# A change to a kernel

A Trainium2 kernel in raw Bass for eight cores. Each change is traced through the code before it is run; then its result is given, and at the end why.

## The inputs

From the reference program:

~~~python
kernel_name = 'mk_seq_preln_d1_jaxref_r8_b2f98b'
_drawn_inputs = setup_inputs
def setup_inputs(seed: int=0):
    np.random.seed(seed)
    _w = jnp.asarray
    def _L0_attn_setup():
        import jax, jax.numpy as jnp
        import numpy as np
        N_HEADS = 32
        ROPE_THETA = 10000.0
        def _rope_cos_sin(sl, head_dim, dtype):
            inv_freq = 1.0 / ROPE_THETA ** (jnp.arange(0, head_dim, 2, dtype=jnp.float32) / head_dim)
            pos = jnp.arange(sl, dtype=jnp.float32)
            freqs = pos[:, None] * inv_freq[None, :]
            emb = jnp.concatenate([freqs, freqs], axis=-1)
            return (jnp.cos(emb).astype(dtype), jnp.sin(emb).astype(dtype))
        def _rotate_half(x):
            h = x.shape[-1] // 2
            return jnp.concatenate([-x[..., h:], x[..., :h]], axis=-1)
        key = jax.random.key(seed)
        ks = jax.random.split(key, 5)
        bs, sl, hs = (2, 256, 512)
        scale = hs ** (-0.5)
        return {'hidden_states': jax.random.normal(ks[0], (bs, sl, hs), jnp.float32), 'wq': jax.random.normal(ks[1], (hs, hs), jnp.float32) * scale, 'wk': jax.random.normal(ks[2], (hs, hs), jnp.float32) * scale, 'wv': jax.random.normal(ks[3], (hs, hs), jnp.float32) * scale, 'wo': jax.random.normal(ks[4], (hs, hs), jnp.float32) * scale}
    _L0_attn_in = _L0_attn_setup()
    def _L0_ffn_setup():
        import jax, jax.numpy as jnp
        import numpy as np
        import math
        B, S, IN, OUT = (4, 256, 512, 512)
        E, R, K = (8, 64, 128)
        SCALE = 64.0 / 64.0
        MULTIPLIER = 1.0
        key = jax.random.key(seed)
        ks = jax.random.split(key, 6)
        return {'x': jax.random.normal(ks[0], (B, S, IN), jnp.float32), 'W_org': jax.random.normal(ks[1], (OUT, IN), jnp.float32) * 0.02, 'lora_down': jax.random.normal(ks[2], (E, IN, R), jnp.float32) * 0.02, 'lora_up': jax.random.normal(ks[3], (E, R, OUT), jnp.float32) * 0.02, 'lora_keys': jax.random.normal(ks[4], (E, K), jnp.float32), 'Wq': jax.random.normal(ks[5], (K, IN), jnp.float32) * 0.02}
    _L0_ffn_in = _L0_ffn_setup()
    _d = {'L0_attn_hidden_states': _L0_attn_in['hidden_states'], 'L0_attn_wq': _L0_attn_in['wq'], 'L0_attn_wk': _L0_attn_in['wk'], 'L0_attn_wv': _L0_attn_in['wv'], 'L0_attn_wo': _L0_attn_in['wo'], 'L0_ffn_W_org': _L0_ffn_in['W_org'], 'L0_ffn_lora_down': _L0_ffn_in['lora_down'], 'L0_ffn_lora_up': _L0_ffn_in['lora_up'], 'L0_ffn_lora_keys': _L0_ffn_in['lora_keys'], 'L0_ffn_Wq': _L0_ffn_in['Wq']}
    _x0 = _d['L0_attn_hidden_states']
    _d['L0_attn_hidden_states'] = jax.random.normal(jax.random.fold_in(jax.random.key(seed), 1), (2, 1024, 512), dtype=_x0.dtype)
    del _x0
    return _d
def setup_inputs(seed=0):
    import zlib
    import numpy as np
    out = dict(_drawn_inputs(seed))
    spreads = {}
    factors = {'L0_ffn_lora_keys': 23.6, 'L0_ffn_Wq': 27.221}
    for name, (base, spread) in spreads.items():
        noise = np.random.default_rng([zlib.crc32(name.encode()), seed]).standard_normal(out[name].shape)
        drawn = base * np.exp(spread * noise) if base else spread * noise
        out[name] = jnp.asarray(drawn.astype(out[name].dtype))
    for name, factor in factors.items():
        out[name] = (out[name] * factor).astype(out[name].dtype)
    return out
~~~

## The kernel

This version passes the check below. Parts that the changes do not touch are left out, as marked.

~~~python
from contextlib import ExitStack
import concourse.bass as bass
from concourse import mybir
ALU = mybir.AluOpType
ACT = mybir.ActivationFunctionType
AX = mybir.AxisListType
F32 = mybir.dt.float32
F32R = mybir.dt.float32r
BF16 = mybir.dt.bfloat16
P = 128
CORES = 8
HEADS = 32
THETA = 10000.0
EPS = 1e-5
EXPERTS, RANK, KEY = 8, 64, 128
EARLY_BLOCKS = {1: [(0, 0)], 2: [(0, 1)], 3: [(1, 0)], 4: [(1, 1)], 9: [(0, 2)], 10: [(1, 2)], 11: [(2, 0), (2, 1)]}
DMA = 16
# ... lines 18 to 20 left out
class Sizes:
    def __init__(s, seq, dim):
        s.S, s.D = seq, dim
        s.HD = dim // HEADS
        s.HALF = s.HD // 2
        s.DC = dim // P
        s.CT = 512
        s.NC = seq // s.CT
        s.TT = s.CT // P
# ... lines 30 to 35 left out
        s.ER = EXPERTS * RANK // P
# ... lines 37 to 41 left out
def exact_product(pe, out, a_hi, a_lo, b_hi, b_lo, first, last, **how):
    pe.matmul(out, a_hi, b_hi, start=first, stop=False, **how)
    pe.matmul(out, a_hi, b_lo, start=False, stop=False, **how)
    return pe.matmul(out, a_lo, b_hi, start=False, stop=last, **how)
NEWTON_STEPS = 4
def rsqrt_newton(dve, small, s_step, base, s_sqrt, roots):
# ... lines 48 to 53 left out
    dve.scalar_tensor_tensor(out=t, in0=t, scalar=0.25, in1=h, op0=ALU.mult, op1=ALU.add).then_inc(s_step, 1)
# ... lines 55 to 57 left out
class Stacks:
    def __init__(s, nc, z, sb, sem):
        s.z = z
        s.q = [sb(f"q_stack{n}", [P, z.NC, z.GH, z.CT], BF16) for n in range(2)]
        s.k = [sb(f"k_stack{n}", [P, z.NC, z.GH, z.CT], BF16) for n in range(2)]
# ... lines 63 to 65 left out
        s.parts = {n: nc.dram_tensor(f"{n}_parts", [z.NC * z.G, 3, 2, z.HALF, z.GH, z.CT], BF16,
                                     kind="Internal").ap() for n in "qk"}
    def third(s, sb):
        z = s.z
        s.q.append(sb("q_stack2", [P, z.NC, z.GH, z.CT], BF16))
        s.k.append(sb("k_stack2", [P, z.NC, z.GH, z.CT], BF16))
    def load(s, sp, g, tc):
# ... lines 73 to 75 left out
        for part, n in Q_RUNS:
            sp.dma_start(s.q[par][row:row + z.HD * n, tc].rearrange("p h t -> p (h t)"),
                         own_q[z.HD * part:z.HD * (part + n)]).then_inc(s.s_loaded[par][tc], DMA)
            row += z.HD * n
        row = 0
        for part, times in K_PARTS:
            src = own_k[z.HD * part:z.HD * (part + 1)].rearrange("(a p) t -> a p t", a=1)
            sp.dma_start(s.k[par][row:row + z.HD * times, tc].rearrange("p h t -> p (h t)"),
                         src.broadcast_to([times, z.HD, z.GH * z.CT])).then_inc(s.s_loaded[par][tc], DMA)
            row += z.HD * times
    def loaded(s, eng, g, tc):
        eng.wait_ge(s.s_loaded[g % RING][tc], DMA * STACK_LOADS * (g // RING + 1))
class RowMax:
    AHEAD = 11
    SPREAD = [0, 4, 7, 10, 12, 17, 21, 25, 29, 33, 36, 38, 40]
    def __init__(s, nc, z, c, stacks, sb, sem):
# ... lines 92 to 102 left out
        def tiles(qc):
            for qt in range(z.TT):
                for kc in range(qc + 1):
                    width = z.CT if kc < qc else (qt + 1) * P
                    n = z.CT // width
# ... lines 108 to 122 left out
        s.before = s.turn_at[0, z.NC - 1] + 1
# ... lines 124 to 132 left out
    def fill(s, pe, banks, lo, hi):
        z = s.z
        for k in range(lo, hi):
# ... lines 136 to 146 left out
            for j in range(heads):
                mm = pe.matmul(bank[:, j * width:(j + 1) * width], s.stacks.q[par][0:z.ROWS, qc, h0 + j, qt * P:(qt + 1) * P],
                               s.stacks.k[par][0:z.ROWS, kc, h0 + j, 0:width],
                               start=(j == 0), stop=(kc < qc), skip_group_check=True)
            if kc == qc:
                last_keys = bank[:, 0:heads * width].rearrange("p (h k) -> p h k", h=heads)[:, :, width - P:]
                after = s.c["causal"][:, :].rearrange("p (a k) -> p a k", a=1).broadcast_to([P, heads, P])
                mm = pe.matmul(last_keys, s.c["ident_b"][:, :], after, start=False, stop=True, skip_group_check=True)
            mm.then_inc(s.s_item, 1)
# ... lines 156 to 163 left out
    def take(s, dve, banks, lo, hi):
        z = s.z
        for k in range(lo, hi):
# ... lines 167 to 169 left out
            if kind == "turn":
                wait(dve, s.s_rows[what], DMA * g)
# ... lines 172 to 189 left out
    def load_rows(s, act, g, qc):
        act.wait_ge(s.s_taken, s.turn_at[g, qc] + 1)
        act.dma_start(s.stacks.q[g % RING][s.z.ROWS:s.z.ROWS + MP, qc], s.rows[qc][:, :]).then_inc(s.s_rows[qc], DMA)
class Values:
# ... lines 194 to 199 left out
    def copy(s, pool, g, chunk):
        z = s.z
        to = s.group[g % 2][:, chunk * z.TT:(chunk + 1) * z.TT, :, 0:z.HD]
        pool.tensor_copy(to.rearrange("p t h f -> p (t h) f"),
                         s.all[:, chunk, g].rearrange("p t (h f) -> p (t h) f", f=z.HD)).then_inc(s.s_group, 1)
    def residual(s):
        return s.all[:, :, :, :, :].rearrange("p c g t f -> p (c g t f)").rearrange("p (n d) -> p n d", n=s.z.KT)
class Finish:
    def __init__(s, nc, z, c, sb, sem):
        s.z, s.c = z, c
        s.LAST = z.G // 2 - 1
        s.raw = sb("out_raw", [P, z.NC, z.CT], F32)
# ... lines 212 to 235 left out
    def rows_out(s, sp, g):
        sp.wait_ge(s.s_raw, s.z.NC * (g + 1))
        sp.dma_start(s.bounce[g].rearrange("h r t -> (h r) t"),
                     s.raw[:, :, :].rearrange("p c t -> p (c t)")).then_inc(s.s_bounce, DMA)
    def sums_in(s, sp, g):
        z = s.z
        sp.wait_ge(s.s_bounce, DMA * (g + 1))
        wait(sp, s.s_back, DMA * g)
        sp.dma_start(s.sums[:, :], s.bounce[g][:, z.HD].rearrange("h (x y) -> h x y", x=P // z.GH)).then_inc(s.s_sums, DMA)
    def rows_in(s, sp, g):
        z, half = s.z, 64 * (g % 2)
        sp.wait_ge(s.s_bounce, DMA * (g + 1))
        wait(sp, s.s_div, g // 2)
        sp.dma_start(s.num[half:half + 64, :], s.bounce[g][:, 0:z.HD]).then_inc(s.s_num, DMA)
    def invert(s, dve, g):
        dve.wait_ge(s.s_sums, DMA * (g + 1))
        dve.reciprocal(s.sums[:, :], s.sums[:, :]).then_inc(s.s_inv, 1)
    def inverse_out(s, sp, g):
        sp.wait_ge(s.s_inv, g + 1)
        sp.dma_start(s.inverse[g].rearrange("h (x y) -> h x y", x=P // s.z.GH), s.sums[:, :]).then_inc(s.s_back, DMA)
    def inverse_in(s, sp, g):
        z, half = s.z, 64 * (g % 2)
        sp.wait_ge(s.s_back, DMA * (g + 1))
        one = s.inverse[g:g + 1].rearrange("a h t -> h a t").broadcast_to([z.GH, z.HD, z.S])
        sp.dma_start(s.inv[half:half + 64, :], one).then_inc(s.s_spread, DMA)
    def divide(s, eng, pair):
        eng.wait_ge(s.s_num, DMA * (2 * pair + 2))
        eng.wait_ge(s.s_spread, DMA * (2 * pair + 2))
        wait(eng, s.s_lo, pair)
        eng.tensor_tensor(s.attn[:, :], s.num[:, :], s.inv[:, :], ALU.mult).then_inc(s.s_div, 1)
    def upper(s, eng, copy, pair):
        eng.wait_ge(s.s_div, pair + 1)
        copy(s.hi[:, pair, :], s.attn[:, :]).then_inc(s.s_hi, 1)
# ... lines 269 to 271 left out
    def divide_first(s, dve):
        dve.wait_ge(s.s_num, DMA * (s.z.G - 1))
        dve.wait_ge(s.s_spread, DMA * (s.z.G - 1))
# ... lines 275 to 283 left out
    def turn_last(s, pe, chunk, bank):
        z = s.z
        pe.wait_ge(s.s_raw, z.NC * (z.G - 1) + chunk + 1)
        for t in range(z.TT):
            mm = pe.transpose(bank[:, t * P:(t + 1) * P], s.raw[:, chunk, t * P:(t + 1) * P], s.c["ident"][:, :])
        mm.then_inc(s.s_turned, 1)
# ... lines 290 to 299 left out
    def turn_back(s, pe, chunk, bank):
        pe.wait_ge(s.s_last, chunk + 1)
        for t in range(s.z.TT):
            mm = pe.matmul(bank[64:, t * P:(t + 1) * P], s.attn_last[:, t].rearrange("p h f -> p (h f)"), s.c["ident"][:, :],
                           start=True, stop=True)
        mm.then_inc(s.s_rows, 1)
    def cols(s, chunk):
        return slice(chunk * s.z.CT, (chunk + 1) * s.z.CT)
    def upper_last(s, eng, copy, chunk, bank):
        eng.wait_ge(s.s_rows, chunk + 1)
        copy(s.hi[64:, s.LAST, s.cols(chunk)], bank[64:, :]).then_inc(s.s_hi, 1)
    def lower_last(s, dve, chunk, bank):
        cols = s.cols(chunk)
        dve.wait_ge(s.s_hi, s.LAST + chunk + 2)
        dve.tensor_tensor(s.lo[64:, s.LAST, cols], bank[64:, :], s.hi[64:, s.LAST, cols].bitcast(F32),
                          ALU.subtract).then_inc(s.s_lo, 1)
def project_tile(pe, z, c, finish, bank, n, blocks):
    cols = slice(n * P, (n + 1) * P)
    for k in blocks:
        pe.wait_ge(finish.s_lo, k + 1 + (n // z.TT + 1 if k == finish.LAST else 0))
        mm = exact_product(pe, bank, finish.hi[:, k, cols], finish.lo[:, k, cols], c["wo_hi"][:, k], c["wo_lo"][:, k],
                           k == 0, k == finish.LAST, skip_group_check=True)
    return mm
def layer_kernel(nc, z, x, w_in, rope, w_o, w_org, down_t, up, keys_t, wq, out):
    with ExitStack() as keep:
        def sb(name, shape, dt):
            return keep.enter_context(nc.sbuf_tensor(name, shape, dt))
        def sem(name):
            return keep.enter_context(nc.semaphore(name))
        c = {
            "ident": sb("ident", [P, P], F32),
# ... lines 331 to 340 left out
        for name, blocks, width in (("wo", z.DC, z.D), ("down", z.ER, z.D), ("w_org", 1, z.D), ("up", z.ER, P),
                                    ("wq", 1, z.D), ("keys", 1, EXPERTS)):
            c[name] = sb(name, [P, blocks, width], F32)
        for name in ("wo", "down"):
# ... lines 345 to 348 left out
        pairs = [keep.enter_context(nc.psum_tensor(f"bank_pair{n}", [P, 2, z.CT], F32)) for n in range(2)]
        singles = [keep.enter_context(nc.psum_tensor(f"bank{n}", [P, z.CT], F32)) for n in range(4, 8)]
        attention_phase(nc, z, c, x, (w_o, down_t, w_org, up, wq, keys_t), stacks, row_max, values, finish, pairs, singles)
        banks = [pair[:, n] for pair in pairs for n in range(2)] + [bank[:, :] for bank in singles]
        ffn_phase(nc, z, c, values, finish, banks, out)
def project_phase(nc, z, c, x, w_in, rope, stacks, row_max, values):
    NU = z.NU
    QKC = 2 * z.D
    with ExitStack() as ctx:
        def sb(name, shape, dt):
            return ctx.enter_context(nc.sbuf_tensor(name, shape, dt))
        def sem(name):
            return ctx.enter_context(nc.semaphore(name))
# ... lines 362 to 364 left out
        parts = [sb(f"parts{n}", [P, 3, 2, z.CT], BF16) for n in range(2)]
# ... lines 366 to 368 left out
        xhi = sb("xhi", [P, z.NC, z.DC, z.CT], F32R)
        xlo = sb("xlo", [P, z.NC, z.DC, z.CT], F32R)
        table = sb("table", [P, z.NC, 2, z.CT], F32)
        prod = sb("prod", [P, 2, 4, z.CT], F32)
        rot = sb("rot", [P, 2, 2, z.CT], F32)
        rest = wraw[0][:, 0:2 * z.CT].rearrange("p (e t) -> p e t", e=2)
# ... lines 375 to 378 left out
        pu = ctx.enter_context(nc.psum_tensor("pu", [P, 2, 2, z.CT], F32))
        pv = ctx.enter_context(nc.psum_tensor("pv", [P, z.D], F32))
        spare = ctx.enter_context(nc.psum_tensor("spare_bank", [P, z.CT], F32))
# ... lines 382 to 406 left out
        SECTIONS = [slice(n * z.D, (n + 1) * z.D) for n in range(3)]
# ... lines 408 to 418 left out
        def store_part(eng, i, p, part):
# ... lines 420 to 422 left out
            for half in range(2):
                dst = to[g:g + z.GH, part, half].rearrange("g e h t -> g (e h) t")
                eng.dma_start(dst, parts[n % 3][:, part, half, :]).then_inc(s_put[n % 3], DMA)
        @block.sync
        def _(sp):
            def load_x(i):
                wait(sp, s_xn, z.TT * i)
                for t in range(z.TT):
                    row = i * z.CT + t * P
                    sp.dma_start(xin[:, t, :], x[row:row + P, :]).then_inc(s_x[t], DMA)
# ... lines 433 to 438 left out
            def load_first_stacks(g, tc):
# ... lines 440 to 442 left out
                for n in first:
                    sp.wait_ge(s_put[n % 3], 6 * DMA * (n // 3 + 1))
                stacks.load(sp, g, tc)
            load_x(0)
            for n, cols in enumerate(SECTIONS):
                for k in range(z.DC):
                    sp.dma_start(wraw[k][:, cols], w_in[k * P:(k + 1) * P, cols]).then_inc(s_wraw[n], DMA)
                if n < z.NC:
                    sp.dma_start(table[:, n], rope[n]).then_inc(s_table[n], DMA)
# ... lines 452 to 462 left out
            for n in range(NU * z.NC - 3, NU * z.NC):
                sp.wait_ge(s_put[n % 3], 6 * DMA * (n // 3 + 1))
        def split_rest(eng, n, k):
            cols = SECTIONS[n]
            eng.wait_ge(s_whi, n * z.DC + k + 1)
            eng.tensor_tensor(wlo[:, k, cols], wraw[k][:, cols], whi[:, k, cols].bitcast(F32), ALU.subtract).then_inc(s_wlo[n], 1)
# ... lines 469 to 476 left out
        def _(pool):
            pool.memset(c["ident"][:, :], 0.0).then_inc(s_setup, 1)
# ... lines 479 to 481 left out
            for m in (c["ident"], c["ident_b"]):
# ... lines 483 to 486 left out
            def rotate(i):
                for u in range(NU):
# ... lines 489 to 495 left out
                    pool.tensor_tensor(ro[:, 1], pr[:, 2], pr[:, 3], ALU.add).then_inc(s_rot, 1)
# ... lines 497 to 523 left out
            for chunk in range(z.NC):
                pool.wait_ge(s_vout, z.TT * (chunk + 1))
                values.copy(pool, 0, chunk)
        @block.scalar
        def _(act):
# ... lines 529 to 531 left out
            def upper(i, t):
                act.wait_ge(s_tr, z.TT * i + t + 1)
                act.copy(x_tile(xhi, i, t), turned(i, t)).then_inc(s_xhi, 1)
            def part1(i, u):
                n = NU * i + u
                wait(act, s_put[n % 3], 6 * DMA * (n // 3))
# ... lines 538 to 541 left out
                act.copy(parts[n % 3][:, 0], rot[:, n % 2]).then_inc(s_p1, 1)
            def part2(i, u):
                act.wait_ge(s_rest, NU * i + u + 1)
                act.copy(parts[(NU * i + u) % 3][:, 1], rest[:, :, :]).then_inc(s_p2, 1)
# ... lines 546 to 548 left out
            def store_v(n):
                act.wait_ge(s_v, n + 1)
                act.copy(values.all[:, n // z.TT, :, n % z.TT, :], v_bank(n).rearrange("p (g f) -> p g f", g=z.G)).then_inc(s_vout, 1)
            def whole_hi(n, blocks=range(z.DC)):
                act.wait_ge(s_wraw[n], DMA * z.DC)
                for k in blocks:
                    act.copy(whi[:, k, SECTIONS[n]], wraw[k][:, SECTIONS[n]]).then_inc(s_whi, 1)
# ... lines 556 to 583 left out
        def _(dve):
            def ln_stats(i):
                base = LN_STEPS * i
                for t in range(z.TT):
                    dve.wait_ge(s_x[t], DMA * (i + 1))
# ... lines 589 to 595 left out
                dve.tensor_scalar(small[:, 0], mv[:, :, 1], EPS, None, ALU.add).then_inc(s_ln, 1)
# ... lines 597 to 617 left out
            def units(i, first=0):
                dve.wait_ge(s_table[i], DMA)
# ... lines 620 to 639 left out
            dve.wait_ge(s_table[0], DMA)
# ... lines 641 to 647 left out
        def _(pe):
            pe.wait_ge(c["s_const"], 3)
            def transpose(i, t):
                pe.wait_ge(s_xn, z.TT * i + t + 1)
                wait(pe, s_xlo, i * (z.TT + t - 1))
                for k in range(z.DC):
                    mm = pe.transpose(turned(i, t)[:, k, :], xn[:, t, k * P:(k + 1) * P], c["ident"][:, :])
                mm.then_inc(s_tr, 1)
            def first_half_unit(out, col):
# ... lines 657 to 663 left out
                for k in range(z.DC):
                    mm = pe.matmul(out, whi[:, k, col], xlo[:, 0, k], start=False, stop=(k == z.DC - 1))
                return mm
            def unit(i, p):
                n, u = NU * i + p, ORDER[i][p]
                wait(pe, s_prod, 2 * n - 2)
                for half in range(2):
                    col = slice(u * 2 * P + half * P, u * 2 * P + (half + 1) * P)
                    if n == 0 and half == 0:
                        mm = first_half_unit(pu[:, 0, 0, :], col)
                        continue
                    for k in range(z.DC):
                        if i == 0 and half == 0 and u % z.SG == 0:
                            pe.wait_ge(s_wlo[u // z.SG], k + 1)
                        mm = exact_product(pe, pu[:, p % 2, half, :], whi[:, k, col], wlo[:, k, col],
                                           xhi[:, i, k], xlo[:, i, k], k == 0, k == z.DC - 1)
                mm.then_inc(s_unit, 1)
            def project_v(n, k):
# ... lines 682 to 688 left out
                mm = exact_product(pe, v_bank(n), x_tile(xhi, i, t)[:, k], x_tile(xlo, i, t)[:, k],
                                   whi[:, k, QKC:], wlo[:, k, QKC:], k == 0, k == z.DC - 1)
                if k == z.DC - 1:
                    mm.then_inc(s_v, 1)
# ... lines 693 to 716 left out
def attention_phase(nc, z, c, x, weights, stacks, row_max, values, finish, st, singles):
# ... lines 718 to 721 left out
    WEIGHTS = ("wo", "down", "w_org", "up", "wq", "keys")
# ... lines 723 to 725 left out
    with ExitStack() as ctx:
        def sb(name, shape, dt):
            return ctx.enter_context(nc.sbuf_tensor(name, shape, dt))
        def sem(name):
            return ctx.enter_context(nc.semaphore(name))
        qs, ks = stacks.q, stacks.k
        probs = [sb(f"probs{n}", [P, z.GH, z.CT], F32) for n in range(RING)]
# ... lines 733 to 742 left out
        pieces = [(n, k) for n in ("wo", "down") for k in range(z.DC)]
# ... lines 744 to 746 left out
        def evacuate(eng, copy, g, qc):
            eng.wait_ge(s_pv, NS * g + (z.TT if qc == 0 else NS))
            wait(eng, finish.s_bounce, DMA * g)
            copy(finish.raw[:, qc, :], po[:, :]).then_inc(finish.s_raw, 1)
        @block.sync
        def _(sp):
# ... lines 753 to 756 left out
            def load_residual():
                sp.wait_ge(values.s_group, z.NC * z.G)
                sp.dma_start(values.residual(), x.rearrange("(t p) d -> p t d", p=P)).then_inc(c["s_residual"], DMA)
            for g in range(z.G):
# ... lines 761 to 764 left out
                if g == 0:
                    sp.wait_ge(row_max.s_rows[1], DMA)
                    for name, src in zip(WEIGHTS, weights):
                        sp.dma_start(c[name][:, :, :], src.rearrange("(a p) n -> p a n", p=P)).then_inc(c["s_weights"], DMA)
# ... lines 769 to 787 left out
        def _(pool):
# ... lines 789 to 799 left out
            for g in range(z.G):
                pair = (g - 4) // 2
                for step in range(NS):
                    if step in MASKED:
                        mask(g, step)
                    if step == 3 and g + 1 < z.G:
                        wait(pool, s_pv, NS * g)
                        for chunk in range(z.NC):
                            values.copy(pool, g + 1, chunk)
# ... lines 809 to 816 left out
        def _(act):
            def exps(g, step, pair):
                n = NS * g + step
                w = z.CT - q0(step)
# ... lines 821 to 824 left out
            for g in range(z.G):
                pair = (g - 4) // 2
                for step in range(NS):
                    if step == z.TT + LAG and g < z.G - 1:
                        evacuate(act, act.copy, g, 0)
                    exps(g, step, 0)
                    if step == LAG and 0 < g < z.G - 1:
                        evacuate(act, act.copy, g - 1, 1)
# ... lines 833 to 835 left out
                    if step == 5 and g % 2 == 0 and 0 <= pair < PAIRS_AHEAD:
                        finish.upper(act, act.copy, pair)
                    if step == 3 and g in SPLIT:
                        act.wait_ge(c["s_weights"], DMA * len(WEIGHTS))
                        for name, k in SPLIT[g]:
                            act.copy(c[name + "_hi"][:, k], c[name][:, k]).then_inc(s_hi, 1)
            evacuate(act, act.copy, z.G - 1, 1)
# ... lines 843 to 862 left out
        def _(pe):
            def scores(g, step, pair):
                n = NS * g + step
                qc, kb = STEPS[step]
                if kb == 0 and pair == 0:
                    pe.wait_ge(row_max.s_rows[qc], DMA * (g + 1))
                wait(pe, s_exp, 2 * n + pair - 1)
                for h in (2 * pair, 2 * pair + 1):
                    mm = pe.matmul(st[pair][:, h % 2, 0:z.CT - q0(step)],
                                   ks[g % RING][0:z.ROWS + MP, kb // z.TT, h, kb % z.TT * P:(kb % z.TT + 1) * P],
                                   qs[g % RING][0:z.ROWS + MP, qc, h, q0(step):], start=True, stop=True)
                mm.then_inc(s_qk, 1)
            def weigh(g, step):
# ... lines 876 to 884 left out
                for h in range(z.GH):
                    mm = pe.matmul(po[32 * h:32 * h + 32, q0(step):], vg[g % 2][:, kb, h, :],
                                   probs[step % RING][:, h, 0:z.CT - q0(step)],
                                   start=(kb == 0), stop=(kb == z.TT * (qc + 1) - 1))
                mm.then_inc(s_pv, 1)
# ... lines 890 to 893 left out
                    finish.turn_back(pe, 0, turned)
                for n, k in EARLY_BLOCKS.get(step, ()):
                    if k == 0:
                        pe.wait_ge(row_max.s_taken, len(row_max.items))
                        if early[n] is turned:
                            pe.wait_ge(finish.s_lo, finish.LAST + 2)
                    project_tile(pe, z, c, finish, early[n][:, :], n, [k])
            pe.wait_ge(values.s_ones, 2)
            pe.wait_ge(stacks.s_ones, 2)
            for g in range(z.G):
                for step in range(NS):
                    lo, hi = row_max.slot(g, step)
                    a, d = lo + (hi - lo + 3) // 4, hi - (hi - lo) // 4
                    if g == 2 and step == 0:
                        pe.wait_ge(stacks.s_ones, 3)
                    scores(g, step, 0)
                    row_max.fill(pe, max_banks, lo, a)
                    scores(g, step, 1)
                    row_max.fill(pe, max_banks, a, d)
                    if step >= LAG:
                        weigh(g, step - LAG)
                    elif g > 0:
                        weigh(g - 1, NS - LAG + step)
                    row_max.fill(pe, max_banks, d, hi)
                    if g == z.G - 1:
                        fill_up(step)
            for step in range(NS - LAG, NS):
                weigh(z.G - 1, step)
def ffn_phase(nc, z, c, values, finish, bank, out):
    ER = z.ER
    NT = z.KT
    BT = z.TT
    BATCHES = [range(0, BT), range(BT, BT + 2), range(BT + 2, NT)]
    LATE = NT - 2
    HALVES = [slice(n * z.CT, (n + 1) * z.CT) for n in range(z.NC)]
    with ExitStack() as ctx:
        def sb(name, shape, dt):
            return ctx.enter_context(nc.sbuf_tensor(name, shape, dt))
        def sem(name):
            return ctx.enter_context(nc.semaphore(name))
        def halves(name, shape):
            return sb(name + "_hi", shape, F32R), sb(name + "_lo", shape, F32R)
        res = values.residual()
        up_hi, up_lo = halves("up_scaled", [P, ER, P])
        wf_hi, wf_lo = halves("w_ffn", [P, z.DC, P])
        xt_hi, xt_lo = halves("x2t", [P, z.DC, z.S])
        xn, ot, w_t = c["wo"], c["down"][:, 0:z.NC, :], c["down"][:, z.NC, :]
        stats = sb("stats2", [P, NT, 6], F32)
        mv = sb("mv2", [P, NT, 2], F32)
        small = sb("small2", [P, 4, NT], F32)
        tile_sums = sb("tile_sums", [P, z.DC, LATE + 1], F32)
        total = sb("token_sums", [P, z.DC], F32)
        gate_w = sb("gate_weights", [P, z.DC, EXPERTS], F32)
        neg_max = sb("neg_max", [1, 1], F32)
        exps = sb("gate_exps", [1, EXPERTS + 1], F32)
        ones = sb("ones", [P, P], F32)
        ones_column = ones[:, 0:1]
        inverse = sb("gate_inverse", [P, 1], F32)
        coeff = sb("coeff", [P, ER], F32)
        py = [bank[n] for n in (7, 5, 6, 4, 2, 3, 0, 1)]
        turned = bank[0]
        turns = [bank[n].rearrange("p (k t) -> p k t", k=z.DC) for n in (5, 6, 4, 7)]
        pm = bank[7][:, 0:z.DC * EXPERTS]
        pout = bank[2:4]
        psum, scores, spread = bank[1][:, P:P + z.DC], bank[1][0:1, P + 8:P + 8 + EXPERTS], bank[1][:, P + 16:P + 17 + EXPERTS]
        pd = bank[0]
        pw = [bank[n][:, 0:P] for n in (1, 5, 6, 7)]
        s_ones = sem("ones_set")
        s_y = sem("attn_projected")
        s_res = sem("residual_added")
        s_ln = sem("ln2_steps")
        s_sqrt = sem("sqrt2_ready")
        s_xn = sem("xn2_ready")
        s_tr = sem("transposed2")
        s_xhi = sem("x2t_hi_ready")
        s_xlo = sem("x2t_lo_ready")
        s_part = sem("tile_summed")
        s_gate = sem("gate_pe")
        s_gv = sem("gate_vector")
        s_ge = sem("gate_exp")
# ... lines 974 to 990 stand in the diff
        def batch(q, b):
            return small[:, q, BATCHES[b][0]:BATCHES[b][-1] + 1]
        def row_tile(n):
# ... lines 994 to 1003 stand in the diff
        @block.scalar
        def _(act):
            def root(b):
                act.wait_ge(s_ln, LN_STEPS * b + 3)
                act.activation(batch(1, b), batch(0, b), ACT.Sqrt, scale=0.25).then_inc(s_sqrt, 1)
            def keep(n):
                act.wait_ge(s_tr, n + 1)
                act.copy(tile(xt_hi, n), turns[n % BT]).then_inc(s_xhi, 1)
            def sum_tokens(n):
                for k in range(z.DC):
                    ins = act.activation(tile(xt_lo, n)[:, k], turns[n % BT][:, k], ACT.Copy, accum_out=tile_sums[:, k, n:n + 1])
                ins.then_inc(s_part, 1)
            finish.upper_last(act, act.copy, 1, turned)
            root(0)
            for n in range(NT - 1):
                keep(n)
                if n in ROOT_AFTER:
                    root(ROOT_AFTER[n])
                if n < LATE:
                    sum_tokens(n)
                if n == LATE - 1:
                    act.wait_ge(s_ones, 1)
                    act.activation(neg_max[:, :], ones[0:1, 0:1], ACT.Exp).then_inc(s_ge, 1)
            act.wait_ge(s_gv, 4)
            act.activation(exps[:, 0:EXPERTS], scores, ACT.Exp, bias=neg_max[:, :],
                           accum_out=exps[:, EXPERTS:]).then_inc(s_ge, 1)
            keep(NT - 1)
# ... lines 1031 to 1041 stand in the diff
                dve.wait_ge(s_y, n + 1)
                dve.tensor_tensor(row_tile(n), py[n], row_tile(n), ALU.add).then_inc(s_res, 1)
                dve.wait_ge(s_res, n + 1)
                ins = dve.bn_stats(stats[:, n, :], row_tile(n))
                if any(n == tiles[-1] for tiles in BATCHES):
                    ins.then_inc(s_ln, 1)
            def variance(b):
                dve.wait_ge(s_ln, LN_STEPS * b + 1)
                for n in BATCHES[b]:
                    ins = dve.bn_aggr(mv[:, n, :], stats[:, n, :])
                ins.then_inc(s_ln, 1)
                dve.wait_ge(s_ln, LN_STEPS * b + 2)
                dve.tensor_scalar(batch(0, b), mv[:, BATCHES[b][0]:BATCHES[b][-1] + 1, 1], EPS, None, ALU.add).then_inc(s_ln, 1)
            def inverse_deviation(b):
                rsqrt_newton(dve, [batch(q, b) for q in range(4)], s_ln, LN_STEPS * b + 3, s_sqrt, b + 1)
            def normalize(n):
                wait(dve, s_tr, n - BT + 1)
                dve.tensor_scalar(xn[:, n % BT, :], row_tile(n), mv[:, n, 0:1], small[:, 3, n:n + 1],
                                  ALU.subtract, ALU.mult).then_inc(s_xn, 1)
            def lower(n):
                dve.wait_ge(s_xhi, n + 1)
                if n < LATE:
                    dve.wait_ge(s_part, n + 1)
                dve.tensor_tensor(tile(xt_lo, n), turns[n % BT], tile(xt_hi, n).bitcast(F32),
                                  ALU.subtract).then_inc(s_xlo, 1)
            finish.divide_last(dve, 1, turned)
            dve.wait_ge(c["s_residual"], DMA)
            finish.lower_last(dve, 1, turned)
            add(0)
            for n in range(1, BT):
                add(n)
            dve.wait_ge(s_gate, 1)
            dve.tensor_scalar(gate_w[:, :, :].rearrange("p k e -> p (k e)"), pm, KEY ** -0.5 / z.S, None,
                              ALU.mult).then_inc(s_gv, 1)
            variance(0)
            inverse_deviation(0)
            for n in range(BT):
                normalize(n)
            add(BT)
            add(BT + 1)
            variance(1)
            lower(0)
            inverse_deviation(1)
            normalize(BT)
            normalize(BT + 1)
            lower(1)
            add(BT + 2)
            add(BT + 3)
            variance(2)
            lower(2)
            inverse_deviation(2)
            for n in range(LATE, NT):
                normalize(n)
            for n in range(3, LATE):
                lower(n)
            dve.wait_ge(s_gate, 2)
            dve.tensor_copy(tile_sums[:, :, LATE], psum).then_inc(s_gv, 1)
            dve.wait_ge(s_gv, 2)
            dve.wait_ge(s_part, LATE)
            dve.reduce_sum(total[:, :], tile_sums[:, :, :], AX.X).then_inc(s_gv, 1)
            dve.wait_ge(s_gate, 3)
            dve.wait_ge(s_ge, 1)
            dve.reduce_max(neg_max[:, :], scores, AX.X, negate=True).then_inc(s_gv, 1)
            dve.wait_ge(s_gate, 4)
            dve.reciprocal(inverse[:, :], spread[:, EXPERTS:]).then_inc(s_gv, 1)
            dve.wait_ge(s_gv, 5)
            for half in range(2):
                rows = slice(RANK * half, RANK * (half + 1))
                dve.tensor_scalar(coeff[rows, :], spread[rows, 0:EXPERTS].rearrange("p (k r) -> p k r", r=2)[:, :, half],
                                  inverse[rows, :], None, ALU.mult).then_inc(s_gv, 1)
            dve.wait_ge(s_gv, 7)
            for k in range(ER):
                dve.wait_ge(s_uhi, k + 1)
                dve.scalar_tensor_tensor(out=up_lo[:, k], in0=c["up"][:, k], scalar=coeff[:, k:k + 1],
                                         in1=up_hi[:, k].bitcast(F32), op0=ALU.mult, op1=ALU.subtract).then_inc(s_ulo, 1)
# ... lines 1117 to 1130 stand in the diff
            def project(n):
                early = [k for blocks in EARLY_BLOCKS.values() for tile, k in blocks if tile == n]
                blocks = range(len(early), z.DC)
                project_tile(pe, z, c, finish, py[n], n, blocks).then_inc(s_y, 1)
            def transpose(n):
                pe.wait_ge(s_xn, n + 1)
                wait(pe, s_xlo, n - BT + 1)
                for k in range(z.DC):
                    mm = pe.transpose(turns[n % BT][:, k, :], xn[:, n % BT, k * P:(k + 1) * P], c["ident"][:, :])
                mm.then_inc(s_tr, 1)
            def turn_residual(n):
                chunk, at = n // z.TT, n % z.TT * P
                pe.wait_ge(s_res, max(n, BT + 1) + 1)
                pe.matmul(pout[chunk][:, at:at + P], row_tile(n)[:, 0:P], c["ident"][:, :],
                          start=(at == 0), stop=False, skip_group_check=True)
            finish.turn_last(pe, 1, turned)
            project(0)
            finish.turn_back(pe, 1, turned)
            for n in range(1, BT):
                project(n)
            pe.wait_ge(s_ones, 1)
            pe.wait_ge(s_res, 1)
            for k in range(z.DC):
                mm = pe.matmul(pm[:, k * EXPERTS:(k + 1) * EXPERTS], c["wq"][:, 0, k * P:(k + 1) * P], c["keys"][:, 0, :],
                               start=(k == 0), stop=(k == z.DC - 1), skip_group_check=True)
            mm.then_inc(s_gate, 1)
            for n in range(BT, NT):
                project(n)
# ... lines 1159 to 1165 stand in the diff
                for k in range(z.DC):
                    mm = pe.matmul(psum[:, k:k + 1], xn[:, n % BT, k * P:(k + 1) * P], ones_column,
                                   start=(n == LATE and k == 0), stop=(n == NT - 1), skip_group_check=True)
            mm.then_inc(s_gate, 1)
            transpose(LATE)
            pe.wait_ge(s_gv, 3)
            for k in range(z.DC):
                mm = pe.matmul(scores, total[:, k:k + 1], gate_w[:, k], start=(k == 0), stop=(k == z.DC - 1))
            mm.then_inc(s_gate, 1)
# ... lines 1175 to 1189 stand in the diff
                    if chunk == 0:
                        pe.wait_ge(s_wlo, k + 1)
                    mm = exact_product(pe, pout[chunk], wf_hi[:, k], wf_lo[:, k], xt_hi[:, k, cols], xt_lo[:, k, cols],
                                       False, k == z.DC - 1, skip_group_check=True)
                mm.then_inc(s_final, 1)
def _rotation_tables(z):
    import numpy as np
    inv = (1.0 / np.float32(THETA) ** (np.arange(0, z.HD, 2, dtype=np.float32) / np.float32(z.HD))).astype(np.float32)
    angle = np.arange(z.S, dtype=np.float32)[:, None] * inv[None, :]
    both = np.stack([np.cos(angle), np.sin(angle)]).astype(np.float32)
    rows = np.tile(np.repeat(both.transpose(2, 0, 1), z.GH, axis=0), (4, 1, 1))
    return np.ascontiguousarray(rows.reshape(P, 2, z.NC, z.CT).transpose(2, 0, 1, 3))
def kernel(L0_attn_hidden_states, L0_attn_wq, L0_attn_wk, L0_attn_wv, L0_attn_wo, L0_ffn_W_org,
           L0_ffn_lora_down, L0_ffn_lora_up, L0_ffn_lora_keys, L0_ffn_Wq):
    import numpy as np
    import concourse.bacc as bacc
    from concourse.bass_utils import run_bass_kernel_spmd
    x = np.asarray(L0_attn_hidden_states)
    batches, seq, dim = x.shape
    z = Sizes(seq, dim)
    per_batch = CORES // batches
    def by_half(w):
        w = w.reshape(z.D, z.SG, 4, z.GH, 2, z.HALF)
        return w.transpose(0, 1, 4, 2, 5, 3).reshape(z.D, z.D)
    def core_arrays(core):
        batch, block = divmod(core, per_batch)
        order = np.roll(np.arange(dim), -block * P)
        own = order[:P]
        xb = x[batch][:, order]
        w_q, w_k, w_v = (np.asarray(w)[order] for w in (L0_attn_wq, L0_attn_wk, L0_attn_wv))
        arrays = {
            "x": xb,
            "w_in": np.concatenate([by_half(w_q), by_half(w_k), w_v], axis=1),
            "rope": _rotation_tables(z),
            "w_o": np.asarray(L0_attn_wo)[:, order],
            "w_org": np.asarray(L0_ffn_W_org)[own][:, order],
            "down_t": np.asarray(L0_ffn_lora_down).transpose(0, 2, 1).reshape(EXPERTS * RANK, dim)[:, order],
            "up": np.asarray(L0_ffn_lora_up).reshape(EXPERTS * RANK, dim)[:, own],
            "keys_t": np.asarray(L0_ffn_lora_keys).T,
            "wq": np.asarray(L0_ffn_Wq)[:, order],
        }
        return {"in_" + n: np.ascontiguousarray(a) for n, a in arrays.items()}
    in_maps = [core_arrays(core) for core in range(CORES)]
    nc = bacc.Bacc("TRN2", target_bir_lowering=False, num_devices=CORES, dynamic_dma_scratch_size=1024)
    args = [nc.dram_tensor(n, a.shape, mybir.dt.from_np(a.dtype), kind="ExternalInput").ap() for n, a in in_maps[0].items()]
    args.append(nc.dram_tensor("y", [P, seq], F32, kind="ExternalOutput").ap())
    layer_kernel(nc, z, *args)
    result = run_bass_kernel_spmd(nc, in_maps, core_ids=list(range(CORES)))
    columns = [r["y"].T for r in result.results]
    return np.stack([np.concatenate(columns[b * per_batch:(b + 1) * per_batch], axis=1) for b in range(batches)])
~~~

## The check

Each version is built for the chip and then run in the instruction-level simulator with its race detector on. The run must end, and the outputs must be finite and agree with the reference within bounds. A version can fail by a data race, a semaphore race, a deadlock, NaN or inf, wrong values, a read of memory that it has not written, or a refusal by the build. The simulator fills memory that was never written with NaN and refuses most reads of bytes that still belong to an earlier tile.

## Change 1, to the kernel above

~~~diff
--- before.py
+++ after.py
@@ -974,17 +974,18 @@
         s_uhi = sem("up_hi_ready")
         s_ulo = sem("up_lo_ready")
         s_eff = sem("delta_weight_ready")
-        s_sum = sem("w_ffn_summed")
+        s_sum = sem("w_ffn_even_blocks_copied")
+        s_sum_odd = sem("w_ffn_odd_blocks_copied")
         s_turned = sem("w_ffn_block_transposed")
         s_whi = sem("w_ffn_hi_ready")
         s_wlo = sem("w_ffn_lo_ready")
         s_final = sem("out_chunk_in_psum")
-        s_o = [sem(f"out_chunk_ready{n}") for n in range(z.NC)]
+        s_o = [sem(f"out_piece_ready{n}") for n in range(z.NC + 1)]
         s_out = sem("out_stored")
         LN_STEPS = 3 + NEWTON_STEPS
         TURNED_AFTER = [(), (0, 1, 2, 3), (), (4, 5)]
         ROOT_AFTER = {1: 1, BT: 2}
-        GATE_WAIT = 3
+        AHEAD_OF_SUMS = 6
         block = ctx.enter_context(nc.Block())
         def tile(t, n):
             return t[:, :, n * P:(n + 1) * P]
@@ -994,10 +995,12 @@
             return res[:, n, :]
         @block.sync
         def _(sp):
-            for n in range(z.NC):
+            sp.wait_ge(s_o[0], 1)
+            sp.dma_start(out[:, HALVES[0]], ot[:, 0, :]).then_inc(s_out, DMA)
+            for n, cols in ((1, slice(0, z.CT // 2)), (2, slice(z.CT // 2, z.CT))):
                 sp.wait_ge(s_o[n], 1)
-                sp.dma_start(out[:, HALVES[n]], ot[:, n, :]).then_inc(s_out, DMA)
-            sp.wait_ge(s_out, DMA * z.NC)
+                sp.dma_start(out[:, HALVES[1]][:, cols], ot[:, 1, cols]).then_inc(s_out, DMA)
+            sp.wait_ge(s_out, DMA * (z.NC + 1))
         @block.gpsimd
         def _(pool):
             pool.memset(ones[:, :], 1.0).then_inc(s_ones, 1)
@@ -1031,11 +1034,15 @@
             act.wait_ge(s_gv, 7)
             for k in range(ER):
                 act.activation(up_hi[:, k], c["up"][:, k], ACT.Copy, scale=coeff[:, k:k + 1]).then_inc(s_uhi, 1)
+            act.wait_ge(s_eff, 1)
+            for k in range(1, z.DC, 2):
+                cols = slice(k * P, (k + 1) * P)
+                act.copy(w_t[:, cols], pd[:, cols]).then_inc(s_sum_odd, 1)
             for k in range(z.DC):
                 act.wait_ge(s_turned, k + 1)
                 act.copy(wf_hi[:, k], pw[k]).then_inc(s_whi, 1)
             act.wait_ge(s_final, 2)
-            act.copy(ot[:, 1, :], pout[1]).then_inc(s_o[1], 1)
+            act.copy(ot[:, 1, z.CT // 2:], pout[1][:, z.CT // 2:]).then_inc(s_o[2], 1)
         @block.vector
         def _(dve):
             def add(n):
@@ -1117,14 +1124,16 @@
             for n in range(LATE, NT):
                 lower(n)
             dve.wait_ge(s_eff, 1)
-            for k in range(z.DC):
+            for k in range(0, z.DC, 2):
                 cols = slice(k * P, (k + 1) * P)
-                dve.tensor_tensor(w_t[:, cols], pd[:, cols], c["w_org"][:, 0, cols], ALU.add).then_inc(s_sum, 1)
+                dve.tensor_copy(w_t[:, cols], pd[:, cols]).then_inc(s_sum, 1)
             for k in range(z.DC):
                 dve.wait_ge(s_whi, k + 1)
                 dve.tensor_tensor(wf_lo[:, k], pw[k], wf_hi[:, k].bitcast(F32), ALU.subtract).then_inc(s_wlo, 1)
             dve.wait_ge(s_final, 1)
             dve.tensor_copy(ot[:, 0, :], pout[0]).then_inc(s_o[0], 1)
+            dve.wait_ge(s_final, 2)
+            dve.tensor_copy(ot[:, 1, 0:z.CT // 2], pout[1][:, 0:z.CT // 2]).then_inc(s_o[1], 1)
         @block.tensor
         def _(pe):
             down = (c["down_hi"], c["down_lo"])
@@ -1159,7 +1168,7 @@
                 pe.wait_ge(s_res, BT)
                 for turned_tile in TURNED_AFTER[n - BT]:
                     transpose(turned_tile)
-            for n in range(GATE_WAIT):
+            for n in range(AHEAD_OF_SUMS):
                 turn_residual(n)
             for n in range(LATE, NT):
                 pe.wait_ge(s_xn, n + 1)
@@ -1175,15 +1184,19 @@
             transpose(NT - 1)
             pe.wait_ge(s_ge, 2)
             pe.matmul(spread, ones[0:1, :], exps[:, :], start=True, stop=True).then_inc(s_gate, 1)
-            for n in range(GATE_WAIT, NT):
+            for n in range(AHEAD_OF_SUMS, NT):
                 turn_residual(n)
+            pe.matmul(pd, c["ident"][:, :], c["w_org"][:, 0, :], start=True, stop=False)
             for r in range(ER):
+                pe.wait_ge(s_uhi, r + 1)
+                pe.matmul(pd, up_hi[:, r], down[0][:, r], start=False, stop=False)
+                pe.matmul(pd, up_hi[:, r], down[1][:, r], start=False, stop=False)
                 pe.wait_ge(s_ulo, r + 1)
-                mm = exact_product(pe, pd, up_hi[:, r], up_lo[:, r], down[0][:, r], down[1][:, r], r == 0, r == ER - 1)
+                mm = pe.matmul(pd, up_lo[:, r], down[0][:, r], start=False, stop=(r == ER - 1))
             mm.then_inc(s_eff, 1)
             pe.wait_ge(s_xlo, NT)
             for k in range(z.DC):
-                pe.wait_ge(s_sum, k + 1)
+                pe.wait_ge((s_sum, s_sum_odd)[k % 2], k // 2 + 1)
                 pe.transpose(pw[k], w_t[:, k * P:(k + 1) * P], c["ident"][:, :]).then_inc(s_turned, 1)
             for chunk, cols in enumerate(HALVES):
                 for k in range(z.DC):
~~~

### Trace

1. The diff, hunk by hunk.
 - Semaphores: `s_sum` now counts even blocks, `s_sum_odd` is new, and `s_o` has three entries. `GATE_WAIT = 3` becomes `AHEAD_OF_SUMS = 6`.
 - Sync: one store of output half 0 and two stores of quarter width from `ot[:, 1]`. The last wait is 48 on `s_out`.
 - Scalar: waits `s_eff`, copies `pd` blocks 1 and 3 to `w_t`, and at the end copies only columns 256..511 of `pout[1]`.
 - Vector: copies `pd` blocks 0 and 2 instead of adding `w_org`, then columns 0..255 of `pout[1]`.
 - Tensor: `turn_residual` for 0..5 runs before the token sums. An identity matmul puts `w_org` into `pd`. The three products are opened up with waits on `s_uhi` and `s_ulo`. The wait before each block transpose picks one of two semaphores.

2. Sizes: S = 1024 and D = 512 give NC = 2, TT = BT = 4, DC = 4, ER = 4, NT = 8 and LATE = 6. `banks` lists the two pairs as 0..3 and the singles as 4..7. So `pd` is bank 0, `pout` is banks 2 and 3, and `pw` is banks 1, 5, 6, 7. `py` for n = 0..7 is banks 7, 5, 6, 4, 2, 3, 0, 1.

3. Can `turn_residual(3..5)` hit live data now that it is earlier? It waits `s_res >= max(n, 5) + 1`, which is 6 for n = 0..5. Banks 2 and 3 last held `py[4]` and `py[5]`, read by `add(4)` and `add(5)`, which give `s_res` 5 and 6. Row tiles 3, 4 and 5 are written by then. n = 4 has `at == 0`, so it starts bank 3. n = 5, 6, 7 land on columns whose bits that start cleared, and no other start touches bank 3 between 5 and 6. Closed by the wait of 6.

4. Can that wait deadlock? `add(4)` and `add(5)` on Vector wait `s_y` 5 and 6, from `project(4)` and `project(5)`, issued earlier on Tensor. The transposes after `project(7)` need `s_xn` 5, 6 and `s_xlo` 1, 2. Vector produces those with `lower(0)`, `normalize(4)`, `normalize(5)` and `lower(1)`, before `add(6)`, which only needs `s_y` 7. `project(7)` is not behind these transposes by the table `TURNED_AFTER[3]`. No cycle.

5. The identity matmul `pe.matmul(pd, c["ident"][:, :], c["w_org"][:, 0, :], start=True, stop=False)` has no wait of its own. Who used bank 0 last? `turned` is read by `lower_last`, before `add(0)` on Vector, and `py[6]` is read by `add(6)`. `turn_residual(6)` and `(7)` stand directly in front and wait `s_res` 7 and 8. Bank 0 is free. The result is ident.T @ w_org = w_org, 512 fp32 columns, one bank, and the moving width limit of 512 is met. `w_org` was loaded in the attention phase and still lives in `c`. Mixing fp32 and float32r products in one accumulation already happens in `pout`, where `turn_residual` is fp32 and `exact_product` follows.

6. The loop over r: at r = 0 it waits `s_uhi` 1, does hi×hi and hi×lo, waits `s_ulo` 1, and does lo×hi. r = 3 waits 4 and 4 and sets stop. All are `start=False` after the single start, so the sum is w_org plus the three products. Scalar makes `up_hi` before its new wait on `s_eff`, and Vector makes `up_lo` from `s_uhi`. Neither depends on `s_eff`. Values and order close.

7. Counts of the split copy: Vector blocks 0, 2 give `s_sum` 1, 2; Scalar blocks 1, 3 give `s_sum_odd` 1, 2. Tensor waits `k // 2 + 1`: even 1, odd 1, even 2, odd 2. Each block is written before its transpose. `w_t` is block 2 of `c["down"]`; `ot` is blocks 0 and 1. The `pd` products read `down_hi` and `down_lo`, not these bytes. Scalar reaches `s_turned` waits only after its own copies. No deadlock.

8. What separates the two readers of bank 0? Scalar has `act.wait_ge(s_eff, 1)` then `act.copy(w_t[:, cols], pd[:, cols])` for k = 1, 3. Vector has `dve.wait_ge(s_eff, 1)` then `dve.tensor_copy(w_t[:, cols], pd[:, cols])` for k = 0, 2. Both span 128 partitions of bank 0, in different columns. Vector first has `lower(6)` and `lower(7)`, which may put it after Scalar in time, but neither engine waits on the other. The Trainium skill's PSUM page says that any two engines on one bank and quadrant at once collide, a Scalar read with a Vector read included, and at disjoint columns too. So this pair is an unordered bank conflict.

9. Does the unchanged code around it have the same pattern? `lower(n)` waits `s_xhi`, and `s_part` for n < 6, so it follows both Scalar reads of `turns`. The Scalar read of `scores` waits `s_gv` 4, after the Vector `reduce_max`, and Vector then waits `s_gate` 4 behind `s_ge` 2. `wf_lo` waits `s_whi`. In the printed FFN lines every pair of readers of a bank is ordered. The two-engine read is new here.

10. The output copy: Scalar waits `s_final` 2 and reads `pout[1][:, 256:]`. Vector copies `pout[0]` after `s_final` 1, then waits `s_final` 2 and reads `pout[1][:, 0:256]`. The second chunk is 12 matmuls of 512 columns, at about 216 ns each when warm roughly 2.6 us. The Vector copy of `pout[0]` is one 512-column PSUM read, well under that. Both engines should therefore be parked at `s_final` 2 and start reading bank 3 together, on all four quadrants. No semaphore lies between them. This overlap is expected in time, not only possible.

11. The stores: `s_o[0]` and `s_o[1]` come from Vector and `s_o[2]` from Scalar, one increment each. The three stores cover columns 0..511, 512..767 and 768..1023. Only the full count 48 is awaited on `s_out`, so sharing it is harmless. The bytes of `ot[:, 1]` are disjoint between writers.

12. Weighing. Arithmetic, counts, earlier residual turns and bank reuse all close. What stays open is Scalar and Vector reading one PSUM bank without an order: first bank 0 after `s_eff`, then bank 3 after `s_final` 2, the second nearly certain to overlap. The bytes are disjoint and both accesses are reads, so a detector that looks only at bytes would let them through, and the forecast would then be a pass. By the hardware rule they are a bank conflict. The forecast is a data race in the form of a PSUM bank conflict, with real doubt about whether read against read is reported.

Verdict before the run: it fails with a data race (chance of passing: 42 in 100).

### Result

The version failed with a data race.

~~~text
PsumBankConflict: PSUM bank conflict (core 0): Activation READ(bank_pair0) and the earlier DVE READ(bank_pair0) both use PSUM bank 0, partitions 0-31, and nothing orders them: the earlier instruction is DVE instruction #534 and engine Activation is only synchronized with DVE instructions through #530.
Prior Instruction I-5102 : DVE TensorCopy out=[dt.float32@down_set+1280:[[2048, 128], [1, 128]]] in=[dt.float32@bank_pair0_set+256:[[1024, 128], [1, 128]]]  update:S[w_ffn_even_blocks_copied]++1
Current Instruction I-4944 : ACT TensorCopy wait:S[delta_weight_ready]>=1 out=[dt.float32@down_set+1152:[[2048, 128], [1, 128]]] in=[dt.float32@bank_pair0_set+128:[[1024, 128], [1, 128]]]  update:S[w_ffn_odd_blocks_copied]++1
~~~

## Trying a fix

Step 8 found it: DVE #534 is the even-block copy at column 256 of bank 0, while Activation, synchronized through #530, copies block 1. Step 10 names the same slip in bank 3. Both Scalar reads need a wait on Vector's last read; one bank permits no overlap.

~~~diff
--- before.py
+++ after.py
@@ -1036,4 +1036,5 @@
                 act.activation(up_hi[:, k], c["up"][:, k], ACT.Copy, scale=coeff[:, k:k + 1]).then_inc(s_uhi, 1)
             act.wait_ge(s_eff, 1)
+            act.wait_ge(s_sum, z.DC // 2)
             for k in range(1, z.DC, 2):
                 cols = slice(k * P, (k + 1) * P)
@@ -1043,4 +1044,5 @@
                 act.copy(wf_hi[:, k], pw[k]).then_inc(s_whi, 1)
             act.wait_ge(s_final, 2)
+            act.wait_ge(s_o[1], 1)
             act.copy(ot[:, 1, z.CT // 2:], pout[1][:, z.CT // 2:]).then_inc(s_o[2], 1)
         @block.vector
~~~

`s_sum` reaches 2 only after both even copies, and `s_o[1]` reaches 1 only after Vector's read of bank 3, so both pairs become ordered. The new waits cannot close a cycle: before its even copies Vector needs `keep(7)`, which Scalar has already issued, and block 0's transpose needs only `s_sum` 1. Vector's last copy needs nothing of Scalar's last one. A hidden fault in the earlier residual turns is the remaining risk, and a small one. Chance of passing: 90 in 100.

The patched version passed the check.

The run confirms that the patched version passes in the simulator; it was not run on a chip. The patch cures the fault by ordering Vector's reads before Scalar's in banks 0 and 3, and it gives up the overlap of the two engines there. Tensor's block 1 now also waits for block 2. "one bank permits no overlap" is too wide: different quadrants may overlap. "Both Scalar reads need a wait on Vector's last read" is also too strict: a wait of Vector on Scalar's reads would order each pair as well. The bank 3 wait was not tested alone; that this pair needs an order follows from the code and the rule, not from a run.

## Why change 1 failed

The Trainium skill's PSUM page gives the rule: two engines on one bank and quadrant must be ordered, a Scalar read with a Vector read included. It measured the error, with mostly wrong data for colliding readers, on trn2, so a chip is exposed whenever the reads overlap; whether these do in time was not run. Before the change, Vector alone read `pd` after `s_eff`, and Scalar alone evacuated `pout[1]`.

The trace in hindsight. Step 8 decided it, and the failing run settles the doubt in step 12: the detector does report a read against a read on disjoint columns of one bank. Step 10's second conflict, in bank 3, was never reported, since the message stops at bank 0; the patched version orders that pair too. That it is "nearly certain to overlap" rests on estimated times, not run. The patched version keeps the earlier residual turns and the identity matmul of steps 3 to 6, and its pass agrees with their closing in the simulator.

To carry over. When a PSUM evacuation is split between Scalar and Vector, check that the halves lie in different banks or quadrants, or that a semaphore orders the two engines. Disjoint columns and read-only access do not make a shared bank safe on trn2.
